# A change to a kernel

A Trainium2 kernel in raw Bass. Each change is traced through the code before it is run; then its result is given, and at the end why.

## The inputs

The reference program's inputs, by name, type and shape:

~~~text
L0_attn_x: float32 [2, 2048, 256]
L0_attn_W_attn: float32 [256, 768]
L0_attn_b_attn: float32 [768]
L0_attn_W_proj: float32 [256, 256]
L0_attn_b_proj: float32 [256]
L0_attn_omega: float32 [16, 128]
L0_ffn_Wg: float32 [4, 256]
L0_ffn_bg: float32 [4]
L0_ffn_Wi: float32 [1024, 256]
L0_ffn_Wo: float32 [256, 1024]
L0_ffn_A: float32 [4, 4, 256]
L0_ffn_B: float32 [4, 1024, 4]
L0_c: float32 [2, 256]
L0_wmod: float32 [256, 1536]
~~~

## The kernel

This version passes the check below. Parts that the changes do not touch are left out, as marked.

~~~python
from contextlib import ExitStack
import concourse.bass as bass
from concourse import mybir
P = 128
B, SEQ, C = 2, 2048, 256
H, DH, M = 16, 16, 128
F, E, R = 1024, 4, 4
T = 512
NT = T // P
KT = C // P
FT = F // P
NB = B * SEQ // T
BLOCKS_PER_ROW = SEQ // T
PAIRS = H // 2
GROUP = 4
GROUPS = H // GROUP
VA = P // GROUP
PAIR_ROWS = 2 * DH
XROWS = 3 * PAIR_ROWS + 4
LORA = E * R
LROWS = 96
LOGIT_ROW = 96
EPS_LN = 1e-5
EPS_DEN = 1e-6 * M
Q_SCALE = DH ** -0.5
TILES = 6
PAD = -3.0e38
AHEAD = {0: 1, 1: 1, 2: 2, 3: 1, 5: 1, 6: 1, 7: 1, 8: 1, 9: 2, 10: 1}
assert sum(AHEAD.values()) == 2 * TILES
HALF = PAIRS // 2
# ... lines 31 to 38 stand in the diff
F32 = mybir.dt.float32
F32R = mybir.dt.float32r
CONSTS = {"ident": P, "causal": P, "headsum": VA, "prio": E}
class Signal:
    def __init__(self, sem, per):
        self.sem, self.per = sem, per
    def at(self, n, c):
        return n * self.per + c
def wait(eng, signal, n, c):
    eng.wait_ge(signal.sem, signal.at(n, c))
def build(nc, x, w_attn, b_attn, w_proj, b_proj, omega, wg, bg, wi, wo, lora_a, lora_b, cond, wmod,
          consts, norm_rows, out, parts_out, norms_out):
    ctx = ExitStack()
    with ctx:
        def sb(name, shape, dt=F32):
            return ctx.enter_context(nc.sbuf_tensor(name, shape, dt))
        def sig(name, per=0):
            return Signal(ctx.enter_context(nc.semaphore(name)), per)
        const = sb("const", [P, sum(CONSTS.values())])
        at, cols = 0, {}
# ... lines 59 to 61 left out
        ident, causal, headsum, prio = (cols[name] for name in CONSTS)
        wa_r, wa_l = sb("wa_r", [P, KT, 3 * C], F32R), sb("wa_l", [P, KT, 3 * C], F32R)
        wi_r, wi_l = sb("wi_r", [P, KT, F], F32R), sb("wi_l", [P, KT, F], F32R)
        wo_r, wo_l = sb("wo_r", [P, FT, C], F32R), sb("wo_l", [P, FT, C], F32R)
        wp_ga = sb("wp_ga", [P, B, KT, C])
# ... lines 67 to 74 stand in the diff
        neg_half = sb("neg_half", [P, NT])
        mod1 = sb("mod1", [P, B, 2 * KT])
        mod2 = sb("mod2", [P, B, 2 * C + 2 * KT])
# ... lines 78 to 82 left out
        tok = sb("tok", [P, NT, C])
        xr = sb("xr", [P, NT, C])
# ... lines 85 to 93 left out
        phkT = sb("phkT", [P, 2, 2, T])
        am_phk = sb("am_phk", [P, 3, GROUP, T])
        am = am_phk[:, 0]
        prod_sb = sb("prod_sb", [P, NT, 2, P])
        s_sb = sb("s_sb", [P, NT, P])
        oT_sb = s_sb
        state = sb("state", [P, 2, GROUPS, P])
        den, rden = sb("den", [P, NT, GROUP]), sb("rden", [P, NT, GROUP])
        tg = sb("tg", [P, 2, 2 * C])
# ... lines 103 to 114 left out
        low = am_phk[0:LROWS, 2, 0]
        h_f = am_phk[:, 1, 0:2]
        flat = lambda ap: ap.rearrange("p a t -> p (a t)")
        wmod_raw = [[flat(phq[:, 0])[:, 2 * k * C:2 * (k + 1) * C] for k in range(KT)],
                    [flat(phq[:, 1])[:, 4 * k * C:4 * (k + 1) * C] for k in range(KT)]]
        wa_raw = [flat(phkT[:, k])[:, 0:3 * C] for k in range(KT)]
# ... lines 121 to 132 stand in the diff
        ring = [bank(f"ring{i}") for i in range(4)]
        pa = [bank("pa0"), bank("pa1")]
        prod = ctx.enter_context(nc.psum_tensor("prod", [P, NT, 2, P], F32))
# ... lines 136 to 150 stand in the diff
        late_pe, late_vec, late_act = sig("late_pe"), sig("late_vec"), sig("late_act")
        x_loaded, tok_free = sig("x_loaded", 16), sig("tok_free", 1)
        ln1_vec, ln1_pool, hn_ready = sig("ln1_vec", 10), sig("ln1_pool", 2), sig("hn_ready", 4)
        hT_ps, hT_r, hT_parts = sig("hT_ps", 2), sig("hT_r", 4), sig("hT_parts", 2)
        qk_ps, sq_ready = sig("qk_ps", 4), sig("sq_ready", 4)
        qk_split = sig("qk_split", 4)
# ... lines 157 to 161 left out
        proj_ps, exp_done = sig("proj_ps", PAIRS * TILES), sig("exp_done", PAIRS * TILES)
# ... lines 163 to 165 left out
        s_step, read_ps = sig("s_step", (NT + 1) * GROUPS), sig("read_ps", GROUPS)
        oT_added, o_ps, y_step = sig("oT_added", GROUPS), sig("o_ps", GROUPS), sig("y_step", 3 * GROUPS)
        mod2_set, mod1_set, mod2c_set = sig("mod2_set", 1), sig("mod1_set", 1), sig("mod2c_set", 1)
# ... lines 169 to 183 left out
        x_rows = x.rearrange("b (n t p) c -> (b n) p t c", p=P, t=NT)
        out_rows = out.rearrange("b (n t p) c -> (b n) p t c", p=P, t=NT)
        def block_rows(rows, n):
# ... lines 187 to 199 stand in the diff
            row_bc = lambda ap, w: ap.rearrange("(o c) -> o c", o=1).broadcast_to([P, w])
# ... lines 201 to 232 stand in the diff
                def send(j):
                    wait(sp, qk_split, n, j + 1)
                    for part, src in enumerate((qk_r, qk_l)):
                        sp.dma_start(parts_out[part, j], src[:, j, :].bitcast(F32)).then_inc(qk_out[j // 2].sem, 16)
                for half in range(2):
                    send(2 * half)
                    send(2 * half + 1)
                    wait(sp, norm_split, n, half + 1)
                    rows = slice(2 * half * VA, 2 * (half + 1) * VA)
                    for part, src in enumerate((norm_r, norm_l)):
                        sp.dma_start(norms_out[part, rows], src[rows, :].bitcast(F32)).then_inc(norm_out[half].sem, 16)
                    wait(sp, qk_out[half], n, qk_out[half].per)
                    for copy, part in enumerate((0, 0, 1)):
                        src = parts_out[part, 2 * half:2 * half + 2].rearrange("k (i r) t -> r (k i) t", r=PAIR_ROWS)
                        sp.dma_start(xq[copy * PAIR_ROWS:(copy + 1) * PAIR_ROWS, half]
                                     .rearrange("r k i t -> r (k i) t").bitcast(F32), src).then_inc(moved[half].sem, 16)
                    wait(sp, norm_out[half], n, norm_out[half].per)
                    for part in range(2):
                        for a in range(2):
                            row = 3 * PAIR_ROWS + 2 * part + a
                            src = norms_out[part, rows].rearrange("(k r) t -> k r t", r=VA)[:, a * GROUP:(a + 1) * GROUP]
                            sp.dma_start(xq[row:row + 1, half].bitcast(F32),
                                         src.rearrange("(o k) i t -> o k i t", o=1)).then_inc(moved[half].sem, 16)
            def ffn_stores(n):
                dst = block_rows(out_rows, n)
                for b in range(2):
                    wait(sp, fin, n, b + 1)
# ... lines 260 to 265 stand in the diff
                sp.dma_start(tok[:], block_rows(x_rows, i + 1)).then_inc(x_loaded.sem, 16)
                front_moves(i + 1)
                ffn_stores(i)
                sp.dma_start(xr[:], block_rows(x_rows, i + 1)).then_inc(xr_loaded.sem, 16)
            ffn_stores(NB - 1)
            wait(sp, out_done, NB, out_done.per)
        @block.tensor
        def _(pe):
            def split3(dst, w_r, w_l, v_r, v_l, first, last, shared=False):
                pe.matmul(dst, w_r, v_r, start=first, stop=False, skip_group_check=shared)
                pe.matmul(dst, w_l, v_r, start=False, stop=False, skip_group_check=shared)
# ... lines 277 to 283 stand in the diff
                    for half in range(KT):
                        col = (m * KT + half) * B
                        for k in range(KT):
                            mm = pe.matmul(pa[0][:, col:col + B],
                                      wmod_raw[step][k][:, (which - 2 * step) * C + half * P:][:, 0:P],
# ... lines 289 to 294 stand in the diff
                            mm = pe.matmul(dst[:, b * C:(b + 1) * C], s_rep[:, k, b, :],
                                           wmod_raw[1][k][:, (which - 2) * C:(which - 1) * C],
                                           start=k == 0, stop=k == KT - 1)
                    mm.then_inc(gates_ps.sem, 1)
# ... lines 299 to 304 left out
            def qk(n, j, ks=range(KT)):
                for k in ks:
                    if j == 0:
                        wait(pe, hT_parts, n, k + 1)
                    w = qk_columns(j)
                    mm = split3(qk_bank[j][:], wa_r[:, k, w], wa_l[:, k, w], h_r[:, k, :], h_l[:, k, :],
                                k == 0, k == KT - 1)
                if KT - 1 in ks:
                    mm.then_inc(qk_ps.sem, 1)
            def norms(n, half):
                wait(pe, sq_ready, n, 2 * half + 2)
                if half == 0:
                    wait(pe, qk_split, n, 1)
# ... lines 318 to 321 left out
            def values(n):
                for t in range(NT):
                    dst = pb[t // 2][:, t % 2 * C:(t % 2 + 1) * C]
                    tt = slice(t * P, (t + 1) * P)
                    for k in range(KT):
                        mm = split3(dst, h_r[:, k, tt], h_l[:, k, tt],
                                    wa_r[:, k, 2 * C:3 * C], wa_l[:, k, 2 * C:3 * C], k == 0, k == KT - 1)
# ... lines 329 to 374 stand in the diff
                    if k < 4:
                        mm = pe.matmul(dst[:], omega_x[:, k // 2 * M:(k // 2 + 1) * M], xq[:, p // HALF, k % 2, p % HALF, :],
                                       start=True, stop=True)
                    else:
                        for c in range(2):
                            t = (2 * (k - 4) + c) * P
                            mm = pe.matmul(dst[:, c * 2 * M:(c + 1) * 2 * M], xq[:, p // HALF, 1, p % HALF, t:t + P], omega_x[:],
                                           start=True, stop=True)
                    mm.then_inc(proj_ps.sem, 1)
            def scores(n, q, a):
                if q:
                    wait(pe, exp_done, n, q * TILES + 2 * a + 2)
                if q == 0:
                    wait(pe, exp_done, n, 2 * TILES)
# ... lines 389 to 431 left out
            def attend(n, front_next):
# ... lines 433 to 439 left out
                for gr in range(GROUPS):
# ... lines 441 to 470 left out
                    elif more and front_next:
                        wait(pe, exp_done, n, PAIRS * TILES)
                        transpose1(n + 1)
            def y_transpose(n):
                wait(pe, y_step, n, 3 * GROUPS)
                for k in range(KT):
                    for t in range(NT):
                        mm = pe.transpose(ring[k][:, t * P:(t + 1) * P], y[:, t, k * P:(k + 1) * P], ident)
# ... lines 479 to 484 stand in the diff
                row = n // BLOCKS_PER_ROW
                for t in range(NT):
                    dst = pa[t // 2][:, t % 2 * C:(t % 2 + 1) * C]
# ... lines 488 to 537 left out
            def experts(n, front_next):
# ... lines 539 to 541 left out
                for f in range(FT + 3):
# ... lines 543 to 564 left out
                    if f >= 3:
# ... lines 566 to 569 left out
                        for t in range(NT):
                            tt = slice(t * P, (t + 1) * P)
                            mm = split3(pa[t // 2][:, t % 2 * C:(t % 2 + 1) * C], g_r[:, k % 3, tt], g_l[:, k % 3, tt],
# ... lines 573 to 589 stand in the diff
            setup_mods(1)
# ... lines 591 to 604 stand in the diff
                    norms(n + 1, 0)
                y_transpose(n)
                if front_next:
                    qk(n + 1, 3, [1])
# ... lines 609 to 620 left out
        @block.scalar
        def _(act):
# ... lines 623 to 630 stand in the diff
                    wait(act, hT_ps, n, k + 1)
                    for dst in (h_f, h_r):
                        act.activation(dst[:, k, :], ring[k][:], ACT.Identity, bias=mod1_now[:, KT + k:KT + k + 1],
                                       scale=mod1_now[:, k:k + 1]).then_inc(hT_r.sem, 1)
            def front_qk(n, j):
                wait(act, qk_ps, n, j + 1)
                col = j % 2 * 2 + j // 2
                act.activation(qk_r[:, j, :], qk_bank[j][:], ACT.Identity, bias=qk_bias[:, col:col + 1])
                act.activation(qk_sq[:, j, :], qk_bank[j][:], ACT.Square,
                               bias=qk_bias[:, col:col + 1]).then_inc(sq_ready.sem, 1)
            def front_norm(n, half):
                wait(act, norm_mm, n, half + 1)
                rows = slice(2 * half * VA, 2 * (half + 1) * VA)
                act.activation(norm_r[rows], norm_bank[half][rows], ACT.Copy).then_inc(norm_full.sem, 1)
            def setup_late():
                for q in range(4):
                    act.wait_ge(late_pe.sem, q + 1)
                    w = slice(q % 2 * T, (q % 2 + 1) * T)
# ... lines 649 to 676 stand in the diff
                for gr in range(GROUPS):
                    ahead = 2 * gr + 3
                    if ahead < PAIRS:
                        features(n, ahead, range(4))
                    wait(act, prod_ps, n, 2 * gr + 1)
                    act.activation(prod_sb[:, 0:2].rearrange("p c k m -> p (c k m)"), pb[0],
                                   ACT.Copy).then_inc(copied[0].sem, 1)
# ... lines 684 to 689 left out
            def y_copy(n):
                for k in range(KT):
                    wait(act, yT_ps, n, k + 1)
                    act.activation(yT[:, k, :], ring[k][:], ACT.Copy).then_inc(yT_done.sem, 1)
            def ffn(n, front_next):
                wait(act, ln2_pool, n, 2)
                for t in range(2, NT):
                    act.activation(tok[:, t, :], xr[:, t, :], ACT.Identity, bias=shift[:, t:t + 1],
                                   scale=rstd[:, t:t + 1]).then_inc(h2n_ready[1].sem, 1)
# ... lines 699 to 711 left out
                for f in range(FT + 3):
# ... lines 713 to 717 left out
                    if f == 0:
                        wait(act, rho_ps, n, 1)
                        act.activation(rho, pa[1][:], ACT.Copy).then_inc(rho_done.sem, 1)
# ... lines 721 to 723 left out
                    if 1 <= f <= FT:
# ... lines 725 to 728 left out
                                wait(act, signal, n + 1, signal.per)
                        if k >= 3:
# ... lines 731 to 745 stand in the diff
                    front_qk(n + 1, 1)
                    front_norm(n + 1, 0)
# ... lines 748 to 759 left out
        def _(dve):
            def chain(signal):
                count = [0]
                def step(ins):
                    count[0] += 1
                    ins.then_inc(signal.sem, 1)
                    dve.wait_ge(signal.sem, count[0])
                return step
            def setup_constants():
# ... lines 769 to 775 stand in the diff
                dve.wait_ge(set_act.sem, 1)
                step(dve.tensor_scalar(ex[:, 0, 0:KT * B], s_col, 1.0, None, ALU.add))
                step(dve.reciprocal(exo[:, 0, 0:KT * B], ex[:, 0, 0:KT * B]))
                step(dve.tensor_tensor(s_col, c_col, exo[:, 0, 0:KT * B], ALU.mult))
# ... lines 780 to 782 left out
            def setup_mods(step):
                dve.wait_ge(mods_ps.sem, step + 1)
                mods = pa[0][:, 0:8 * B].rearrange("p (m b) -> p b m", b=B)[:, :, 4 * step:4 * step + 4]
                dst = (mod1, mod2)[step][:, :, (0, 2 * C)[step]:]
                mod_step(dve.tensor_scalar(dst[:, :, 0:KT], mods[:, :, 0:KT], 1.0, None, ALU.add))
# ... lines 788 to 819 stand in the diff
                    mod[:, bass.ds(row, 1), :].rearrange("p o c -> p (o c)")
            def aggregate(n, vec):
# ... lines 822 to 825 left out
                dve.tensor_scalar(neg_mean[:], mv[:, :, 0], -1.0, None, ALU.mult).then_inc(vec.sem, 1)
            def normalize_apply(n, src, pool, ready):
                wait(dve, pool, n, 1)
                for t in range(NT if src is tok else 2):
                    dve.tensor_scalar(tok[:, t, :], src[:, t, :], mv[:, t, 0:1], rstd[:, t:t + 1],
                                      ALU.subtract, ALU.mult).then_inc(ready.sem, 1)
# ... lines 832 to 851 left out
            def split_qk(n, j):
                wait(dve, sq_ready, n, j + 1)
                col = j % 2 * 2 + j // 2
                dve.scalar_tensor_tensor(qk_l[:, j, :], qk_bank[j][:], qk_bias[:, col:col + 1],
                                         qk_r[:, j, :].bitcast(F32), ALU.add, ALU.subtract).then_inc(qk_split.sem, 1)
            def split_norm(n, half):
                wait(dve, norm_full, n, half + 1)
                rows = slice(2 * half * VA, 2 * (half + 1) * VA)
                dve.tensor_tensor(norm_l[rows], norm_bank[half][rows], norm_r[rows].bitcast(F32),
                                  ALU.subtract).then_inc(norm_split.sem, 1)
# ... lines 862 to 868 left out
            def setup_late():
                for q in range(4):
                    dve.wait_ge(late_act.sem, q + 1)
                    w = slice(q % 2 * T, (q % 2 + 1) * T)
                    dve.tensor_tensor(wi_l[:, q // 2, w], ring[q][:], wi_r[:, q // 2, w].bitcast(F32),
                                      ALU.subtract).then_inc(late_vec.sem, 1)
# ... lines 875 to 893 stand in the diff
                                  score_bank(q, a)[:].rearrange("p (c t) -> p c t", c=NT),
                                  over_tiles(causal, NT), ALU.min).then_inc(am_done.sem, 1)
            def advance_state(n, gr):
# ... lines 897 to 901 left out
                dve.tensor_copy(s_sb[:, 0, :], start).then_inc(s_step.sem, 1)
                for c in range(NT):
                    wait(dve, s_step, n, c0 + c + 1)
                    after = s_sb[:, c + 1, :] if c + 1 < NT else state[:, 1, gr, :]
                    dve.tensor_tensor(after, s_sb[:, c, :], prod[:, c, 1, :], ALU.add).then_inc(s_step.sem, 1)
            def add_reads(n, gr):
                wait(dve, read_ps, n, gr + 1)
                dve.tensor_tensor(oT_sb[:], prod_sb[:, :, 0, :], prod[:, :, 1, :], ALU.add).then_inc(oT_added.sem, 1)
# ... lines 910 to 1039 left out
            def finish(n):
                wait(dve, wo_mm, n, FT)
                for t in range(NT):
                    dve.scalar_tensor_tensor(tg[:, t // 2, t % 2 * C:(t % 2 + 1) * C],
                                             pa[t // 2][:, t % 2 * C:(t % 2 + 1) * C], w1[:, t:t + 1], gb_now,
                                             ALU.mult, ALU.mult).then_inc(scaled.sem, 1)
# ... lines 1046 to 1050 left out
            def ffn_rest(n, front_next):
                wait(dve, lg_done, n, 1)
                wait(dve, low_high, n, 1)
                dve.tensor_tensor(low[64:96, :].bitcast(F32R), lg[64:96], low[64:96, :], ALU.subtract).then_inc(low_split.sem, 1)
# ... lines 1055 to 1058 left out
                experts(n)
                finish(n)
            setup_constants()
# ... lines 1062 to 1078 stand in the diff
                    split_qk(n + 1, 2)
                residual(n)
                if front_next:
# ... lines 1082 to 1097 left out
        @block.gpsimd
        def _(pool):
            def setup():
# ... lines 1101 to 1120 stand in the diff
                wait(pool, vec, n, 2 * NT + 2)
                wait(pool, sem, n, 1)
                pool.tensor_tensor(shift[:], neg_mean[:], rstd[:], ALU.mult).then_inc(sem.sem, 1)
            def attend(n, front_next):
                row = n // BLOCKS_PER_ROW
                src = mod2[:, row, 0:2 * C] if isinstance(n, int) else \
                    mod2[:, bass.ds(row, 1), 0:2 * C].rearrange("p o c -> p (o c)")
                pool.tensor_copy(mod2_now[:], src).then_inc(mod2_set.sem, 1)
                if front_next:
                    rstd_of(n + 1, ln1_vec, ln1_pool)
            def residual(n):
                wait(pool, xr_loaded, n, 16)
# ... lines 1133 to 1142 stand in the diff
                rstd_of(i, ln2_vec, ln2_pool)
                wait(pool, scaled, i + 1, NT)
            attend(NB - 1, False)
            residual(NB - 1)
            rstd_of(NB - 1, ln2_vec, ln2_pool)
def constants():
    import numpy as np
    r = np.arange(P)
    ident = np.eye(P, dtype=np.float32)
# ... lines 1152 to 1158 left out
    rows = np.zeros((4, 2 * M), np.float32)
    for part in range(2):
# ... lines 1161 to 1166 left out
def kernel(**inputs):
# ... lines 1168 to 1178 left out
    parts_out = nc.dram_tensor("qk_parts", (2, 4, P, T), F32, kind="Internal").ap()
    norms_out = nc.dram_tensor("norm_parts", (2, P, T), F32, kind="Internal").ap()
# ... lines 1181 to 1183 left out
~~~

## The check

Each version is built for the chip and then run in the instruction-level simulator with its race detector on. The run must end, and the outputs must be finite and agree with the reference within bounds. A version can fail by a data race, a semaphore race, a deadlock, NaN or inf, wrong values, a read of memory that it has not written, or a refusal by the build. The simulator fills memory that was never written with NaN and refuses most reads of bytes that still belong to an earlier tile.

## Change 1, to the kernel above

~~~diff
--- before.py
+++ after.py
@@ -31,8 +31,7 @@
 def qk_columns(j):
     kind, half = j % 2, j // 2
     return slice(kind * C + half * P, kind * C + (half + 1) * P)
-ATTN_LOADS = 8
-LATE_LOADS = 5 + E
+LORA_TILES = FT // 2
 ALU = mybir.AluOpType
 ACT = mybir.ActivationFunctionType
 AX = mybir.AxisListType
@@ -67,8 +66,6 @@
         low_t = sb("low_t", [P, KT, P])
         lora_w = sb("lora_w", [LROWS, F], F32R)
         omega_x = sb("omega_x", [XROWS, 2 * M], F32R)
-        om_r, om_l = sb("om_r", [DH, M], F32R), sb("om_l", [DH, M], F32R)
-        nrow_r = sb("nrow_r", [4, 2 * M], F32R)
         qk_bias = sb("qk_bias", [P, 4])
         v_bias = sb("v_bias", [P, C])
         bg_row = sb("bg_row", [P, E])
@@ -121,12 +118,12 @@
         wi_raw = [flat(am_phk[:, 2, 2 * k:2 * k + 2]) for k in range(2)]
         wo_raw = [flat(am[:, 2 * k:2 * k + 2]) for k in range(KT)]
         low_raw = tg[:, 1, 0:C]
-        om_f, nrow_f = am_phk[0:DH, 1, 3, 0:M], am_phk[0:4, 1, 3, M:3 * M]
-        bp_row = flat(phkT[:, 0])[:, 3 * C:4 * C]
-        gate_tmp = [am_phk[:, 1, 2 + q].rearrange("p (b c) -> p b c", b=B) for q in range(2)]
-        wp = flat(s_sb[:]).rearrange("p (k c) -> p k c", k=KT)
-        ga_rows = prod_sb[:, 1:3].rearrange("p b k m -> p b (k m)")
-        lora_raw = prod_sb[:, 0, 0, :].rearrange("p (t e r) -> p t e r", t=FT, e=E)
+        om_f = am_phk[0:XROWS, 1, 3, 0:2 * M]
+        bp_row = tg[:, 1, C:2 * C]
+        half_sign = tok[:, 0:B]
+        ga_rows, wp = xr[:, 0:B], xr[:, B:B + KT]
+        gb_rows = mod2[:, :, 0:C]
+        lora_raw = prod_sb[:, 0, 0, :].rearrange("p (e t r) -> p t e r", t=FT, e=E)
         s_rep = tg[:].rearrange("p b n -> p (b n)")[:, 0:KT * B * P].rearrange("p (k b m) -> p k b m", k=KT, b=B)
         def bank(name):
             return ctx.enter_context(nc.psum_tensor(name, [P, 512], F32))
@@ -136,15 +133,19 @@
         pb = [prod[:, 2 * b:2 * b + 2].rearrange("p c k m -> p (c k m)") for b in range(2)]
         qk_bank = [pa[0], pa[1], ring[2], ring[3]]
         norm_bank = [pa[0], ring[0]]
+        wo_bank, low_bank, lora_bank = [pa[0], pa[1], ring[0], ring[1]], ring[2], [ring[3], pa[0]]
+        lead_bank = [pb[0], pb[1], pa[1], ring[0]]
         z_bank = [ring[3], ring[1], ring[0], ring[2]]
         score_bank = lambda q, a: (pa if q else pb)[a]
         proj_bank = lambda tile: pb[tile % 2] if tile < 2 * TILES else ring[tile % 4]
         ld_cond, ld_x, ld_const = sig("ld_cond"), sig("ld_x"), sig("ld_const")
         ld_mod = [sig("ld_mod0"), sig("ld_mod1")]
-        ld_attn, ld_late, ld_low = sig("ld_attn"), sig("ld_late"), sig("ld_low")
-        om_parts, om_moved = sig("om_parts"), sig("om_moved")
-        set_const, set_silu, set_wa, set_mod = (sig("set_" + x) for x in ("const", "silu", "wa", "mod"))
-        set_gate = [sig("set_ga"), sig("set_gb")]
+        ld_wa, ld_bias, ld_om, ld_wi, ld_wo = (sig("ld_" + x) for x in ("wa", "bias", "om", "wi", "wo"))
+        ld_lora, ld_wp, ld_low = sig("ld_lora"), sig("ld_wp"), sig("ld_low")
+        om_zero, om_high, om_done = sig("om_zero"), sig("om_high"), sig("om_done")
+        set_const, set_silu, set_mod = (sig("set_" + x) for x in ("const", "silu", "mod"))
+        wa_high, wa_low = sig("wa_high"), sig("wa_low")
+        gates_sb, set_gate = sig("gates_sb"), sig("set_gate")
         set_act, mods_ps, gates_ps, set_pool = sig("set_act"), sig("mods_ps"), sig("gates_ps"), sig("set_pool")
         wp_done = sig("wp_done")
         bias_gated = sig("bias_gated")
@@ -187,13 +188,13 @@
             return rows[n] if isinstance(n, int) else rows[bass.ds(n, 1)].rearrange("o p t c -> p (o t) c")
         def over_tiles(row, k):
             return row.rearrange("p (o w) -> p o w", o=1).broadcast_to([P, k, row.shape[1]])
+        def lora_cols(tile, half):
+            return tile.rearrange("r (p h t) -> r h t p", h=2, t=LORA_TILES)[:, half]
         def last_bc(ap, k):
             return ap.broadcast_to([ap.shape[0], ap.shape[1], k])
         block = ctx.enter_context(nc.Block())
         @block.sync
         def _(sp):
-            def move(dst, src):
-                return sp.dma_start(dst.bitcast(F32), src.bitcast(F32))
             def load(signal, *pairs):
                 for dst, src in pairs:
                     sp.dma_start(dst, src, allow_slow_non_contiguous=True).then_inc(signal.sem, 16)
@@ -201,32 +202,26 @@
             load(ld_cond, *((cT[:, k, :], cond[:, k * P:(k + 1) * P].rearrange("b p -> p b")) for k in range(KT)))
             load(ld_x, (tok[:], x_rows[0]))
             load(ld_const, (const[:], consts))
-            for half, w in enumerate((slice(0, 2 * C), slice(2 * C, 6 * C))):
-                load(ld_mod[half], *((wmod_raw[half][k], wmod[k * P:(k + 1) * P, w]) for k in range(KT)))
-            load(ld_attn, (om_f, omega), (nrow_f, norm_rows),
-                 (wa_raw[0], w_attn[0:P, :]), (wa_raw[1], w_attn[P:C, :]),
-                 (qk_bias[:], b_attn[0:2 * C].rearrange("(j p) -> p j", p=P)),
-                 (v_bias[:], row_bc(b_attn[2 * C:3 * C], C)), (bp_row, row_bc(b_proj, C)),
-                 (bg_row[:], row_bc(bg, E)))
-            late = [(wi_raw[k].rearrange("p (t d) -> p t d", t=FT // 2),
-                     wi.rearrange("(k t p) d -> k p t d", k=2, p=P)[k]) for k in range(2)]
-            late += [(wo_raw[k], wo[k * P:(k + 1) * P, :]) for k in range(KT)]
-            late += [(wp, w_proj.rearrange("(k p) n -> p k n", p=P))]
-            late += [(lora_raw[:, :, e, :], lora_b[e].rearrange("(t p) r -> p t r", p=P)) for e in range(E)]
-            assert len(late) == LATE_LOADS
-            for dst, src in late:
-                sp.dma_start(dst, src).then_inc(ld_late.sem, 16)
+            w_rows = lambda w, k, cols: w[k * P:(k + 1) * P, cols]
+            load(ld_mod[0], *((wmod_raw[0][k], w_rows(wmod, k, slice(0, 2 * C))) for k in range(KT)))
+            load(ld_wa, *((wa_raw[k], w_rows(w_attn, k, slice(0, 3 * C))) for k in range(KT)))
+            load(ld_bias, (qk_bias[:], b_attn[0:2 * C].rearrange("(j p) -> p j", p=P)))
+            sp.wait_ge(om_zero.sem, 1)
+            load(ld_om, *((om_f[k * PAIR_ROWS + a * DH:k * PAIR_ROWS + (a + 1) * DH, a * M:(a + 1) * M], omega)
+                          for a in range(2) for k in range(3)))
+            load(ld_om, (om_f[3 * PAIR_ROWS:XROWS, :], norm_rows))
+            load(ld_mod[1], *((wmod_raw[1][k], w_rows(wmod, k, slice(2 * C, 6 * C))) for k in range(KT)))
+            load(ld_bias, (v_bias[:], row_bc(b_attn[2 * C:3 * C], C)))
+            load(ld_wi, *((wi_raw[k].rearrange("p (t d) -> p t d", t=FT // 2),
+                           wi.rearrange("(k t p) d -> k p t d", k=2, p=P)[k]) for k in range(2)))
+            load(ld_wo, *((wo_raw[k], w_rows(wo, k, slice(0, F))) for k in range(KT)))
+            load(ld_lora, (lora_raw.rearrange("p t e r -> p e t r"), lora_b.rearrange("e (p t) r -> p e t r", p=P)))
             sp.wait_ge(set_pool.sem, 1)
             a_rows = lora_a.rearrange("e r d -> (e r) d")
-            for q in range(3):
-                sp.dma_start(low_raw[32 * q:32 * q + LORA, :], a_rows).then_inc(ld_low.sem, 16)
-            sp.dma_start(low_raw[LOGIT_ROW:LOGIT_ROW + E, :], wg).then_inc(ld_low.sem, 16)
-            sp.wait_ge(om_parts.sem, 4)
-            for a in range(2):
-                for k, part in enumerate((om_r, om_l, om_r)):
-                    row = k * PAIR_ROWS + a * DH
-                    move(omega_x[row:row + DH, a * M:(a + 1) * M], part[:]).then_inc(om_moved.sem, 16)
-            move(omega_x[3 * PAIR_ROWS:XROWS, :], nrow_r[:]).then_inc(om_moved.sem, 16)
+            load(ld_low, *((low_raw[32 * q:32 * q + LORA, :], a_rows) for q in range(3)),
+                 (low_raw[LOGIT_ROW:LOGIT_ROW + E, :], wg))
+            load(ld_wp, (bp_row, row_bc(b_proj, C)), (wp, w_proj.rearrange("(k p) n -> p k n", p=P)),
+                 (bg_row[:], row_bc(bg, E)))
             sp.sem_inc(out_done.sem, out_done.per)
             sp.sem_inc(scaled.sem, scaled.per)
             def front_moves(n):
@@ -260,6 +255,8 @@
                     sp.dma_start(dst[:, 2 * b:2 * b + 2, :],
                                  tg[:, b, :].rearrange("p (t c) -> p t c", t=2)).then_inc(out_done.sem, 16)
             front_moves(0)
+            sp.wait_ge(wp_done.sem, B)
+            sp.sem_inc(tok_free.sem, 1)
             sp.dma_start(xr[:], x_rows[0]).then_inc(xr_loaded.sem, 16)
             with sp.Fori(0, NB - 1) as i:
                 wait(sp, tok_free, i, 1)
@@ -277,7 +274,7 @@
                 return pe.matmul(dst, w_r, v_l, start=False, stop=last, skip_group_check=shared)
             def setup_mods(step):
                 pe.wait_ge(ld_mod[step].sem, 16 * KT)
-                pe.wait_ge(set_silu.sem, 4)
+                pe.wait_ge(set_silu.sem, 3)
                 for m, which in enumerate((1, 0, 4, 3)):
                     if m // 2 != step:
                         continue
@@ -289,6 +286,7 @@
                                       sT[:, k, :], start=k == 0, stop=k == KT - 1)
                 mm.then_inc(mods_ps.sem, 1)
             def setup_gates():
+                pe.wait_ge(set_silu.sem, 4)
                 for which, dst in ((2, pb[0]), (5, pb[1])):
                     for b in range(B):
                         for k in range(KT):
@@ -329,46 +327,48 @@
                     if t % 2:
                         mm.then_inc(v_ps.sem, 1)
             def setup_late():
-                pe.wait_ge(ld_late.sem, 16 * LATE_LOADS)
+                pe.wait_ge(ld_wi.sem, 16 * 2)
                 wait(pe, norm_split, 0, 2)
+                wait(pe, qk_split, 0, 4)
                 for k in range(KT):
                     for half in range(2):
                         for t in range(4):
                             mm = pe.transpose(ring[2 * k + half][:, t * P:(t + 1) * P],
                                               wi_raw[half][:, t * C + k * P:t * C + (k + 1) * P], ident)
                         mm.then_inc(late_pe.sem, 1)
+                pe.wait_ge(ld_wo.sem, 16 * KT)
                 pe.wait_ge(set_mod.sem, 4)
-                for gate in set_gate:
-                    pe.wait_ge(gate.sem, 3)
                 for q in range(4):
+                    if q >= 2:
+                        pe.wait_ge(late_vec.sem, q - 1)
                     for t in range(2):
                         for k in range(KT):
                             f = (2 * q + t) * P
-                            mm = pe.transpose((*pa, *pb)[q][:, (t * KT + k) * P:(t * KT + k + 1) * P],
+                            mm = pe.transpose(wo_bank[q][:, (t * KT + k) * P:(t * KT + k + 1) * P],
                                               wo_raw[k][:, f:f + P], ident)
                     mm.then_inc(late_pe.sem, 1)
                 pe.wait_ge(ld_low.sem, 16 * 4)
-                pe.wait_ge(late_vec.sem, 1)
+                pe.wait_ge(late_vec.sem, 3)
                 for k in range(KT):
-                    mm = pe.transpose(ring[0][:, k * P:(k + 1) * P], low_raw[:, k * P:(k + 1) * P], ident)
+                    mm = pe.transpose(low_bank[:, k * P:(k + 1) * P], low_raw[:, k * P:(k + 1) * P], ident)
                 mm.then_inc(late_pe.sem, 1)
                 pe.wait_ge(set_pool.sem, 9)
-                pe.wait_ge(late_vec.sem, 3)
                 for half, src in enumerate((mk1, mk2)):
-                    for t in range(4):
-                        mm = pe.transpose(ring[1 + half][0:LROWS, t * P:(t + 1) * P], src[:, t, :], ident)
+                    pe.wait_ge(late_vec.sem, 4 + half)
+                    for t in range(LORA_TILES):
+                        mm = pe.transpose(lora_bank[half][0:LROWS, t * P:(t + 1) * P], src[:, t, :], ident)
                     mm.then_inc(late_pe.sem, 1)
-                pe.wait_ge(late_act.sem, 8)
-                pe.wait_ge(late_vec.sem, 8)
-            def features(n, p, tiles=range(TILES)):
+            def features(n, p, tiles=range(TILES), lead=False):
                 for k in tiles:
                     tile = p * TILES + k
-                    dst = proj_bank(tile)
+                    dst = lead_bank[tile % 4] if lead else proj_bank(tile)
                     if tile == 0:
                         wait(pe, moved[0], n, moved[0].per)
                     if tile == PAIRS // 2 * TILES:
                         wait(pe, moved[1], n, moved[1].per)
-                    if 2 <= tile < 2 * TILES:
+                    if lead and tile >= 4:
+                        wait(pe, exp_done, n, tile - 3)
+                    if not lead and 2 <= tile < 2 * TILES:
                         wait(pe, exp_done, n, tile - 1)
                     if tile >= 2 * TILES + 4:
                         wait(pe, exp_done, n, tile - 3)
@@ -479,6 +479,7 @@
                     mm.then_inc(yT_ps.sem, 1)
             def projection(n, front_next):
                 wait(pe, yT_done, n, KT)
+                pe.wait_ge(wp_done.sem, B)
                 if front_next:
                     wait(pe, qk_split, n + 1, 2)
                     wait(pe, norm_split, n + 1, 1)
@@ -573,17 +574,18 @@
                                         wo_r[:, k, :], wo_l[:, k, :], k == 0 and t % 2 == 0, k == FT - 1, True)
                         mm.then_inc(wo_mm.sem, 1)
             pe.wait_ge(ld_const.sem, 16)
+            setup_mods(0)
             transpose1(0)
-            setup_mods(0)
-            pe.wait_ge(set_wa.sem, 4 * KT)
+            pe.wait_ge(wa_low.sem, KT)
             pe.wait_ge(set_mod.sem, 2)
             for k in range(KT):
                 for j in range(2):
                     qk(0, j, [k])
-            for j in range(2, 4):
-                qk(0, j)
+            qk(0, 2)
             norms(0, 0)
+            qk(0, 3)
             norms(0, 1)
+            pe.wait_ge(wa_low.sem, 2 * KT)
             values(0)
             wait(pe, qk_split, 0, 4)
             wait(pe, norm_split, 0, 1)
@@ -591,14 +593,13 @@
             wait(pe, v_done, 0, 2)
             setup_gates()
             setup_late()
-            pe.wait_ge(om_moved.sem, 16 * 7)
-            pe.nop().then_inc(tok_free.sem, 1)
-            pe.wait_ge(bias_gated.sem, 1)
-            features(0, 0)
-            features(0, 1)
+            pe.wait_ge(om_done.sem, 1)
+            pe.wait_ge(gates_sb.sem, 2)
+            pe.wait_ge(late_vec.sem, 8)
+            features(0, 0, lead=True)
+            features(0, 1, lead=True)
             pe.wait_ge(late_act.sem, 11)
             pe.wait_ge(late_vec.sem, 10)
-            pe.wait_ge(wp_done.sem, B)
             def after_attend(n, front_next):
                 if front_next:
                     qk(n + 1, 3, [0])
@@ -623,8 +624,19 @@
             def setup():
                 act.wait_ge(ld_cond.sem, 16 * KT)
                 act.activation(sT[:], cT[:], ACT.Exp, scale=-1.0).then_inc(set_act.sem, 1)
-                act.wait_ge(ld_attn.sem, 16 * ATTN_LOADS)
+                act.wait_ge(ld_wa.sem, 16 * KT)
+                qk, v = slice(0, 2 * C), slice(2 * C, 3 * C)
+                for k in range(KT):
+                    act.activation(wa_r[:, k, qk], wa_raw[k][:, qk], ACT.Copy, scale=Q_SCALE).then_inc(wa_high.sem, 1)
+                for k in range(KT):
+                    act.activation(wa_r[:, k, v], wa_raw[k][:, v], ACT.Copy).then_inc(wa_high.sem, 1)
+            def setup_bias():
+                act.wait_ge(ld_bias.sem, 16 * 2)
                 act.activation(qk_bias[:], qk_bias[:], ACT.Copy, scale=Q_SCALE).then_inc(set_act.sem, 1)
+            def setup_gates():
+                for q, dst in enumerate((ga_rows, gb_rows)):
+                    act.wait_ge(gates_ps.sem, q + 1)
+                    act.activation(dst, pb[q].rearrange("p (b c) -> p b c", b=B), ACT.Copy).then_inc(gates_sb.sem, 1)
             def front_hT(n):
                 wait(act, mod1_set, n, 1)
                 for k in range(KT):
@@ -649,28 +661,29 @@
                     act.activation(wi_r[:, q // 2, w], ring[q][:], ACT.Copy).then_inc(late_act.sem, 1)
                 for q in range(4):
                     act.wait_ge(late_pe.sem, 5 + q)
-                    act.activation(wo_r[:, 2 * q:2 * q + 2, :].rearrange("p t c -> p (t c)"), (*pa, *pb)[q][:],
+                    act.activation(wo_r[:, 2 * q:2 * q + 2, :].rearrange("p t c -> p (t c)"), wo_bank[q][:],
                                    ACT.Copy).then_inc(late_act.sem, 1)
                 act.wait_ge(late_pe.sem, 9)
-                act.activation(low_t[:].rearrange("p k m -> p (k m)"), ring[0][:, 0:KT * P],
+                act.activation(low_t[:].rearrange("p k m -> p (k m)"), low_bank[:, 0:KT * P],
                                ACT.Copy).then_inc(late_act.sem, 1)
                 for half in range(2):
                     act.wait_ge(late_pe.sem, 10 + half)
-                    act.activation(lora_w[:, half * T:(half + 1) * T], ring[1 + half][0:LROWS, :],
+                    act.activation(lora_cols(lora_w[:], half), lora_bank[half][0:LROWS, :].rearrange("r (t p) -> r t p", p=P),
                                    ACT.Copy).then_inc(late_act.sem, 1)
-            def features(n, q, tiles):
+            def features(n, q, tiles, lead=False):
                 for k in tiles:
                     tile = q * TILES + k
+                    bank_of = lead_bank[tile % 4] if lead else proj_bank(tile)
                     wait(act, proj_ps, n, tile + 1)
                     slot = q // 2 % 2
                     if k >= 4:
                         c = 2 * (k - 4) * P
                         dst = am_phk[:, 1 + slot, 2 * (q % 2):2 * (q % 2) + 2, c:c + 2 * P]\
                             .rearrange("p a (c m) -> p c a m", c=2)
-                        src = proj_bank(tile)[:].rearrange("p (c a m) -> p c a m", c=2, a=2)
+                        src = bank_of[:].rearrange("p (c a m) -> p c a m", c=2, a=2)
                     else:
                         dst = (phq[:, slot, 2 * (q % 2) + k // 2, :], phkT[:, q % 2, k // 2, :])[k % 2]
-                        src = proj_bank(tile)[:]
+                        src = bank_of[:]
                     act.activation(dst, src, ACT.Exp).then_inc(exp_done.sem, 1)
             def attend(n, front_next):
                 features(n, 2, range(TILES))
@@ -731,15 +744,17 @@
                             wait(act, wo_mm, n, k - 2)
                         act.activation(g_r[:, k % 3, :], g[:, k % 4, :], ACT.Copy).then_inc(g_high.sem, 1)
             setup()
+            setup_bias()
+            front_hT(0)
             act.wait_ge(set_act.sem, 2)
-            front_hT(0)
-            for j in range(4):
-                front_qk(0, j)
-            front_norm(0, 0)
-            front_norm(0, 1)
+            for half in range(2):
+                front_qk(0, 2 * half)
+                front_qk(0, 2 * half + 1)
+                front_norm(0, half)
+            setup_gates()
             setup_late()
-            features(0, 0, range(TILES))
-            features(0, 1, range(TILES))
+            features(0, 0, range(TILES), lead=True)
+            features(0, 1, range(TILES), lead=True)
             def after_attend(n, front_next):
                 if front_next:
                     front_qk(n + 1, 0)
@@ -769,7 +784,7 @@
                 for tile, value in ((neg_half[:], -0.5), (state[:], 0.0),
                                     (v_ones[:, :, :, DH:VA], 1.0)):
                     dve.memset(tile, value).then_inc(set_const.sem, 1)
-                dve.memset(omega_x[:].bitcast(F32), 0.0).then_inc(om_parts.sem, 1)
+                dve.memset(om_f, 0.0).then_inc(om_zero.sem, 1)
             def setup_silu():
                 step = chain(set_silu)
                 c_col, s_col = (ap[:].rearrange("p k b -> p (k b)") for ap in (cT, sT))
@@ -788,32 +803,23 @@
                 mod_step(dve.tensor_copy(dst[:, :, KT:2 * KT], mods[:, :, KT:2 * KT]))
                 if step == 0:
                     dve.tensor_copy(mod1_now[:], mod1[:, 0, :]).then_inc(mod1_set.sem, 1)
-            def setup_attention():
-                dve.wait_ge(ld_attn.sem, 16 * ATTN_LOADS)
-                dve.tensor_copy(om_r[:], om_f).then_inc(om_parts.sem, 1)
-                dve.tensor_copy(nrow_r[:], nrow_f).then_inc(om_parts.sem, 1)
-                qk, v = slice(0, 2 * C), slice(2 * C, 3 * C)
+            def setup_omega():
+                low = slice(PAIR_ROWS, 2 * PAIR_ROWS)
+                dve.wait_ge(ld_om.sem, 16 * 7)
+                dve.tensor_copy(omega_x[:], om_f).then_inc(om_high.sem, 1)
+                dve.wait_ge(om_high.sem, 1)
+                dve.tensor_tensor(omega_x[low, :], om_f[low, :], omega_x[low, :].bitcast(F32),
+                                  ALU.subtract).then_inc(om_done.sem, 1)
+            def setup_wa(cols):
                 for k in range(KT):
-                    dve.tensor_scalar(wa_r[:, k, qk], wa_raw[k][:, qk], Q_SCALE, None, ALU.mult).then_inc(set_wa.sem, 1)
-                    dve.tensor_copy(wa_r[:, k, v], wa_raw[k][:, v]).then_inc(set_wa.sem, 1)
-                setup_mods(0)
-                dve.wait_ge(om_parts.sem, 2)
-                dve.tensor_tensor(om_l[:], om_f, om_r[:].bitcast(F32), ALU.subtract).then_inc(om_parts.sem, 1)
-                dve.wait_ge(set_wa.sem, 2 * KT)
-                for k in range(KT):
-                    dve.scalar_tensor_tensor(wa_l[:, k, qk], wa_raw[k][:, qk], Q_SCALE, wa_r[:, k, qk].bitcast(F32),
-                                             ALU.mult, ALU.subtract).then_inc(set_wa.sem, 1)
-                    dve.tensor_tensor(wa_l[:, k, v], wa_raw[k][:, v], wa_r[:, k, v].bitcast(F32),
-                                      ALU.subtract).then_inc(set_wa.sem, 1)
-            def setup_gates():
-                for q, dst in enumerate((ga_rows, mod2[:, :, 0:C])):
-                    step = chain(set_gate[q])
-                    raw = pb[q].rearrange("p (b c) -> p b c", b=B)
-                    half_sign, twice_abs = gate_tmp
-                    dve.wait_ge(gates_ps.sem, q + 1)
-                    step(dve.tensor_scalar(half_sign, raw, 0.0, 0.5, ALU.is_ge, ALU.subtract))
-                    step(dve.scalar_tensor_tensor(twice_abs, raw, 4.0, half_sign, ALU.mult, ALU.mult))
-                    step(dve.scalar_tensor_tensor(dst, twice_abs, 0.5, half_sign, ALU.max, ALU.mult))
+                    dve.wait_ge(wa_high.sem, (k if cols == 0 else KT + k) + 1)
+                    w = slice(0, 2 * C) if cols == 0 else slice(2 * C, 3 * C)
+                    if cols == 0:
+                        dve.scalar_tensor_tensor(wa_l[:, k, w], wa_raw[k][:, w], Q_SCALE, wa_r[:, k, w].bitcast(F32),
+                                                 ALU.mult, ALU.subtract).then_inc(wa_low.sem, 1)
+                    else:
+                        dve.tensor_tensor(wa_l[:, k, w], wa_raw[k][:, w], wa_r[:, k, w].bitcast(F32),
+                                          ALU.subtract).then_inc(wa_low.sem, 1)
             def row_of(mod, n):
                 row = n // BLOCKS_PER_ROW
                 return mod[:, row, :] if isinstance(n, int) else \
@@ -875,19 +881,14 @@
                 for q in range(4):
                     dve.wait_ge(late_act.sem, 5 + q)
                     two = slice(2 * q, 2 * q + 2)
-                    dve.tensor_tensor(wo_l[:, two, :].rearrange("p t c -> p (t c)"), (*pa, *pb)[q][:],
+                    dve.tensor_tensor(wo_l[:, two, :].rearrange("p t c -> p (t c)"), wo_bank[q][:],
                                       wo_r[:, two, :].rearrange("p t c -> p (t c)").bitcast(F32),
                                       ALU.subtract).then_inc(late_vec.sem, 1)
                 for half in range(2):
                     dve.wait_ge(late_act.sem, 10 + half)
-                    w = slice(half * T, (half + 1) * T)
-                    dve.tensor_tensor(lora_w[32:64, w], ring[1 + half][32:64, :], lora_w[32:64, w].bitcast(F32),
-                                      ALU.subtract).then_inc(late_vec.sem, 1)
-            def gate_projection():
-                dve.wait_ge(ld_late.sem, 16 * LATE_LOADS)
-                for row in range(B):
-                    dve.tensor_tensor(wp_ga[:, row], wp, over_tiles(ga_rows[:, row], KT),
-                                      ALU.mult).then_inc(wp_done.sem, 1)
+                    dve.tensor_tensor(lora_cols(lora_w[32:64], half),
+                                      lora_bank[half][32:64, :].rearrange("r (t p) -> r t p", p=P),
+                                      lora_cols(lora_w[32:64].bitcast(F32), half), ALU.subtract).then_inc(late_vec.sem, 1)
             def causal_scores(n, q, a):
                 wait(dve, a_ps, n, 2 * q + a + 1)
                 dve.tensor_tensor(am[:, 2 * (q % 2) + a, :].rearrange("p (c t) -> p c t", c=NT),
@@ -1062,17 +1063,21 @@
             ln1_stats(0, True)
             setup_silu()
             normalize_apply(0, tok, ln1_pool, hn_ready)
-            setup_attention()
+            setup_mods(0)
+            setup_wa(0)
             split_h(0, hT_r, 2, hT_parts)
-            for j in range(4):
-                split_qk(0, j)
-            split_norm(0, 0)
-            split_norm(0, 1)
+            setup_wa(1)
+            setup_omega()
+            for half in range(2):
+                split_qk(0, 2 * half)
+                split_qk(0, 2 * half + 1)
+                split_norm(0, half)
+            dve.wait_ge(ld_bias.sem, 16 * 2)
             values(0)
             setup_mods(1)
-            setup_gates()
             setup_late()
-            gate_projection()
+            dve.wait_ge(ld_wp.sem, 16 * 3)
+            dve.wait_ge(bias_gated.sem, 1)
             def after_attend(n, front_next):
                 if front_next:
                     split_norm(n + 1, 0)
@@ -1101,20 +1106,33 @@
                 pool.memset(low_raw, 0.0).then_inc(set_pool.sem, 1)
                 pool.memset(mk1[:], 0.0).then_inc(set_pool.sem, 1)
                 pool.memset(mk2[:], 0.0).then_inc(set_pool.sem, 1)
-                pool.wait_ge(ld_late.sem, 16 * LATE_LOADS)
+            def setup_lora():
+                pool.wait_ge(ld_lora.sem, 16)
                 pool.wait_ge(set_pool.sem, 3)
                 for half, mk in enumerate((mk1, mk2)):
                     for q in range(3):
-                        pool.tensor_copy(mk[:, :, 32 * q:32 * q + LORA],
-                                         lora_raw[:, 4 * half:4 * half + 4].rearrange("p t e r -> p t (e r)"))\
+                        pool.tensor_copy(mk[:, :, 32 * q:32 * q + LORA].rearrange("p t (e r) -> p t e r", r=R),
+                                         lora_raw[:, LORA_TILES * half:LORA_TILES * (half + 1)])\
                             .then_inc(set_pool.sem, 1)
+            def gate(q, rows):
+                pool.wait_ge(gates_sb.sem, q + 1)
+                pool.tensor_scalar(half_sign, rows, 0.0, 0.5, ALU.is_ge, ALU.subtract).then_inc(set_gate.sem, 1)
+                pool.wait_ge(set_gate.sem, 4 * q + 1)
+                pool.tensor_tensor(rows, rows, half_sign, ALU.mult).then_inc(set_gate.sem, 1)
+                pool.wait_ge(set_gate.sem, 4 * q + 2)
+                pool.tensor_scalar(rows, rows, 0.125, 4.0, ALU.max, ALU.mult).then_inc(set_gate.sem, 1)
+                pool.wait_ge(set_gate.sem, 4 * q + 3)
+                pool.tensor_tensor(rows, rows, half_sign, ALU.mult).then_inc(set_gate.sem, 1)
+                pool.wait_ge(set_gate.sem, 4 * q + 4)
             def gate_bias():
-                pool.wait_ge(set_gate[0].sem, 3)
+                pool.wait_ge(ld_wp.sem, 16 * 3)
                 pool.tensor_tensor(mod2[:, :, C:2 * C], ga_rows, over_tiles(bp_row, B), ALU.mult)\
                     .then_inc(bias_gated.sem, 1)
                 pool.wait_ge(bias_gated.sem, 1)
-                pool.wait_ge(set_gate[1].sem, 3)
-                pool.wait_ge(set_mod.sem, 4)
+            def gate_projection():
+                for row in range(B):
+                    pool.tensor_tensor(wp_ga[:, row], wp, over_tiles(ga_rows[:, row], KT),
+                                       ALU.mult).then_inc(wp_done.sem, 1)
             def rstd_of(n, vec, sem):
                 wait(pool, vec, n, 2 * NT + 1)
                 pool.tensor_tensor(rstd[:], var_eps[:], neg_half[:], ALU.pow).then_inc(sem.sem, 1)
@@ -1133,10 +1151,15 @@
                 wait(pool, mod2_set, n, 1)
                 two = xr[:]
                 pool.tensor_tensor(two, two, over_tiles(bpg_now, NT), ALU.add).then_inc(xr_biased.sem, 1)
+            setup()
             pool.wait_ge(set_const.sem, 1)
             rstd_of(0, ln1_vec, ln1_pool)
-            setup()
+            setup_lora()
+            gate(0, ga_rows)
             gate_bias()
+            gate(1, gb_rows)
+            gate_projection()
+            pool.wait_ge(set_mod.sem, 4)
             with pool.Fori(0, NB - 1) as i:
                 attend(i, True)
                 residual(i)
~~~

### Trace

1. Hunks in order.
   - Load counts go; `LORA_TILES` = 4 appears.
   - `om_r`, `om_l` and `nrow_r` go. `om_f` becomes 100 rows in `am_phk[:,1,3]`.
   - `bp_row` moves to `tg[:,1,C:2C]`, `half_sign` to `tok[:,0:2]`, `ga_rows`/`wp` to `xr`, `gb_rows` to `mod2`. `lora_raw` is re-laid.
   - New bank lists are `wo_bank`, `low_bank`, `lora_bank` and `lead_bank`. Load semaphores are split.
   - SP loads are reordered and omega is placed directly. SP waits `wp_done` and raises `tok_free`.
   - PE: `setup_mods(0)` moves earlier, the late transposes use other banks, `features(..., lead=True)` is new, and the `wp_done` wait moves to `projection`.
   - ACT: makes `wa_r` and copies the gates.
   - DVE: `setup_omega`, `setup_wa`, strided lora.
   - Pool: `setup_lora`, `gate`, `gate_projection`.

2. Omega. DVE memsets `om_f` and raises `om_zero`; SP waits for it, then sends 6 + 1 loads = 112, and DVE waits `16 * 7`. Rows 0..95 hold three copies of two 16-row blocks, rows 96..99 the norm rows. `tensor_copy(omega_x[:], om_f)` fills all 100 rows, so no unwritten row is left. After `om_high`, rows 32..63 become full minus rounded. The old order was `om_r, om_l, om_r`, the same. `om_f` is overwritten by exp of q=1; PE waits `om_done` before any tile.

3. Does `ld_bias` deadlock? ACT waits 32 before `front_hT(0)`, and the second load sits behind `om_zero`. That increment is in `setup_constants`, the first DVE work, with no visible dependence on ACT. The intervening SP loads have no wait. Closed.

4. `wa`. ACT raises `wa_high` 1,2 (qk) and 3,4 (v). DVE waits 1,2, then 3,4. PE waits `wa_low` 2 before qk and 4 before `values(0)`. Scaling by 0.25 matches on both parts.

5. Front order. PE runs qk0, qk1, qk2, norms 0, qk3, norms 1. `norms(0,0)` needs `sq_ready` 2 and `qk_split` 1, from ACT and DVE work placed before their norm 0 steps. `norms(0,1)` needs `sq_ready` 4, which ACT reaches after front_norm 0. No cycle. `setup_mods(0)` writes pa0 before qk, and PE waits `set_mod` 2 before qk reuses pa0. `set_silu` 3 covers the multiply into `sT`; `setup_gates` waits the fourth step.

6. Late banks. wi fills ring0..3, after `norm_split` 2 and `qk_split` 4. wo q=0,1 use pa0, pa1 after `set_mod` 4. q=2 uses ring0 after `late_vec` 1, q=3 ring1 after 2. Low uses ring2 after 3, lora half 0 ring3 after 4, half 1 pa0 after 5 (wo q=0 read). Each DVE read follows its ACT read by `late_act`, so both readers are finished. Totals: `late_pe` 11, `late_act` 11, `late_vec` 10, all reached.

7. Gates. PE fills pb0, pb1 after `v_done` 2; ACT copies and raises `gates_sb`. PE waits 2 before reusing pb, so the ACT reads are over. Arithmetic: rows times ±0.5 gives 0.5|g|; max 0.125 times 4 gives max(2|g|, 0.5); times ±0.5 gives sign·max(|g|, 0.25). The old form gives the same. Pool waits are 1,2,3,4 then 5,6,7,8, so each cross-op dependence, the second use of `half_sign` included, is waited for. All operands are SBUF; the Trainium skill's GPSIMD page bars PSUM operands, which explains the copy.

8. Borrowed memory. `half_sign` overwrites tok after `gates_sb` 1, hence after PE passed `transpose1(0)`; matmuls complete in program order by the Trainium skill's TensorE page. `ga_rows` is `xr[:,0:2]` and `wp` is `xr[:,2:4]`, disjoint. SP reloads xr and tok only after `wp_done` 2, following both pool multiplies and all gate steps. `bp_row` is disjoint from `s_rep` (`tg[:,0]`) and `low_raw`; DVE waits `bias_gated` before it can later write tg. `mod2` columns C..2C are written by `gate_bias` and waited for before `attend`.

9. `tok_free`. SP raises it once, then loads xr; later increments depend on block 0's second normalization and so on `xr_loaded`. The wait at i=0 needs 1, already given in SP order. At i=1 it needs 2. No alternative increment can arrive early.

10. Lora layout. Feature f = 8p + t by `"e (p t) r"`. Transposed column t'·128 + p goes through `lora_cols` to 8p + 4·half + t'. Example: half 1, t'=2, p=3 lands at 30 = 8·3+6, correct. ACT's half 1 may run while DVE handles half 0: columns 8p+4..7 against 8p+0..3. Their spans interleave but no byte is shared, so only a detector by bounding ranges would object. Pool copies total 3 + 6 = 9, matching `set_pool` 9.

11. Lead features. Bank is tile%4 of pb0, pb1, pa1, ring0. Tile 4 waits `exp_done` 1, tile 11 waits 8, each the reader of tile-4. First use follows `gates_sb` 2 and `late_vec` 8, covering pa1 (6) and ring0 (7). ACT uses the same list. Does tile 12, `ring[0]`, overwrite tile 11 before its exp? `features` gives tiles 12..15 no wait. `scores` with q == 0 waits `exp_done` 12, which covers it if issued first; the order in `attend` is in left-out lines 433 to 439. This stays open and is not proof of a fault. The same wait covers pa1 (tile 10) and pb.

12. Other overwritten sources: `wa_raw` in phkT is read before `wa_low` 4; `wi_raw`, `wo_raw` and `wmod_raw` are read by PE before the tiles; `lora_raw` is read before `set_pool` 9, which PE waits for. `wp_ga` is guarded by `wp_done` in `projection`. `bg_row` is covered by DVE's `ld_wp` 48.

13. Forecast: no certain fault appears. The riskiest new access is tile 11 in ring0 before tile 12, closed by `wait(pe, exp_done, n, 2 * TILES)` if `scores` leads; next is the interleaved lora write. A pass is the likelier result, with a data race the main alternative.

Verdict before the run: it passes the check (chance of passing: 73 in 100).

### Result

The version passed the check. It also gave the right result on a Trainium2 chip.

## Why change 1 passed

A near version failed with a data race:

~~~text
RaceCondition: Single-core race (core 0)
WRITE(state) without proper synchronization with prior op READ(state) which is Pool instruction #27, but this WRITE is only synchronized with Pool instructions through #22.
Prior Instruction I-3466 :  PL TensorTensor wait:S[set_gate]>=9 out=[dt.float32@mod2_set:[[1032, 128], [516, 2], [1, 256]]] in=[dt.float32@mod2_set:[[1032, 128], [516, 2], [1, 256]], dt.float32@state_set+512:[[1024, 128], [1, 512]]] op=AluOpType.mult  update:S[set_gate]++1
[cut]
~~~

From that version to this one:

~~~diff
--- before.py
+++ after.py
@@ -121,5 +121,5 @@
         om_f = am_phk[0:XROWS, 1, 3, 0:2 * M]
         bp_row = tg[:, 1, C:2 * C]
-        half_sign = flat(state[:, 1]).rearrange("p (b c) -> p b c", b=B)
+        half_sign = tok[:, 0:B]
         ga_rows, wp = xr[:, 0:B], xr[:, B:B + KT]
         gb_rows = mod2[:, :, 0:C]
@@ -257,4 +257,5 @@
             front_moves(0)
             sp.wait_ge(wp_done.sem, B)
+            sp.sem_inc(tok_free.sem, 1)
             sp.dma_start(xr[:], x_rows[0]).then_inc(xr_loaded.sem, 16)
             with sp.Fori(0, NB - 1) as i:
@@ -594,5 +595,4 @@
             setup_late()
             pe.wait_ge(om_done.sem, 1)
-            pe.nop().then_inc(tok_free.sem, 1)
             pe.wait_ge(gates_sb.sem, 2)
             pe.wait_ge(late_vec.sem, 8)
@@ -1118,13 +1118,11 @@
                 pool.wait_ge(gates_sb.sem, q + 1)
                 pool.tensor_scalar(half_sign, rows, 0.0, 0.5, ALU.is_ge, ALU.subtract).then_inc(set_gate.sem, 1)
-                pool.wait_ge(set_gate.sem, 5 * q + 1)
-                pool.tensor_scalar(rows, rows, 4.0, None, ALU.mult).then_inc(set_gate.sem, 1)
-                pool.wait_ge(set_gate.sem, 5 * q + 2)
+                pool.wait_ge(set_gate.sem, 4 * q + 1)
                 pool.tensor_tensor(rows, rows, half_sign, ALU.mult).then_inc(set_gate.sem, 1)
-                pool.wait_ge(set_gate.sem, 5 * q + 3)
-                pool.tensor_scalar(rows, rows, 0.5, None, ALU.max).then_inc(set_gate.sem, 1)
-                pool.wait_ge(set_gate.sem, 5 * q + 4)
+                pool.wait_ge(set_gate.sem, 4 * q + 2)
+                pool.tensor_scalar(rows, rows, 0.125, 4.0, ALU.max, ALU.mult).then_inc(set_gate.sem, 1)
+                pool.wait_ge(set_gate.sem, 4 * q + 3)
                 pool.tensor_tensor(rows, rows, half_sign, ALU.mult).then_inc(set_gate.sem, 1)
-                pool.wait_ge(set_gate.sem, 5 * q + 5)
+                pool.wait_ge(set_gate.sem, 4 * q + 4)
             def gate_bias():
                 pool.wait_ge(ld_wp.sem, 16 * 3)
~~~

The easiest place to break was the scratch buffer `half_sign`, which must stay untouched until Pool's last gate multiply.

It now lies in `tok[:, 0:B]`. Pool runs `gate(0)`, `gate_bias`, `gate(1)`, then `gate_projection`, and `gate(1)` ends on a wait for `set_gate` 8. SP holds at `sp.wait_ge(wp_done.sem, B)`, and only then raises `tok_free`, reloads `xr` and enters the loop that reloads `tok`. That reload therefore follows both uses of `half_sign`.

The near version kept `half_sign` in `state[:, 1]`. I-3466 waits for `set_gate` 9, which is `5 * q + 4` with q = 1, so it is the last multiply of `gate(1)`. The unsynchronized write is likely the `after` write to `state[:, 1, gr, :]` in DVE's `advance_state`; the message does not name the writer. DVE's printed wait on that part of Pool's work is `bias_gated` 1, raised before `gate(1)`. Nothing then tied the state write to that read.

Moving `tok_free` from PE's `nop` to SP, after `wp_done`, also makes that signal cover Pool. The deciding rule, that an overwrite must wait for the last reader and not an earlier instruction of its engine, comes from the message and the code.

The trace in hindsight. The forecast was right. Step 8 decided it: "SP reloads xr and tok only after `wp_done` 2, following both pool multiplies and all gate steps" is the order that the near version lacked for `state`. Step 13 ranked other places as riskier.

Step 10 is false in "Pool copies total 3 + 6 = 9": three are memsets and six are copies, though `set_pool` 9 is right.

Step 9 rested on left-out increments of `tok_free`, and step 11 left the place of `scores` open. The run raised no race over tile 12 in ring0, nor over the interleaved `lora_w` columns of step 10, so both doubts are settled for this check.

To carry over. When setup scratch is moved into a buffer that the main loop rewrites, find the last read of the scratch and check that the buffer's next writer waits on a signal raised after it, not on one raised midway through the same engine's setup.
